# A change to a kernel

A Trainium2 kernel in raw Bass. Each change is traced through the code before it is run; then its result is given, and at the end why.

## The inputs

From the reference program:

~~~python
kernel_name = 'mk_recurrent_d1_jaxref_r8_3ca12a'
~~~

The reference program's inputs, by name, type and shape:

~~~text
L0_attn_x: float32 [8, 512, 128]
L0_attn_ln1_w: float32 [128]
L0_attn_ln1_b: float32 [128]
L0_attn_in_proj_w: float32 [644, 128]
L0_attn_conv_w: float32 [384, 4]
L0_attn_conv_b: float32 [384]
L0_attn_dt_bias: float32 [4]
L0_attn_A_log: float32 [4]
L0_attn_D: float32 [4]
L0_attn_norm_w: float32 [256]
L0_attn_out_proj_w: float32 [128, 256]
L0_attn_ln2_w: float32 [128]
L0_attn_ln2_b: float32 [128]
L0_attn_mlp_w1: float32 [512, 128]
L0_attn_mlp_b1: float32 [512]
L0_attn_mlp_w2: float32 [128, 512]
L0_attn_mlp_b2: float32 [128]
L0_ffn_n1_w: float32 [128]
L0_ffn_n2_w: float32 [128]
L0_ffn_wq: float32 [128, 128]
L0_ffn_wk: float32 [128, 128]
L0_ffn_wv: float32 [128, 128]
L0_ffn_wo: float32 [128, 128]
L0_ffn_qn_w: float32 [8]
L0_ffn_kn_w: float32 [8]
L0_ffn_gate_w: float32 [4, 128]
L0_ffn_e0_up: float32 [256, 128]
L0_ffn_e0_down: float32 [128, 256]
L0_ffn_e1_w1: float32 [256, 128]
L0_ffn_e1_w2: float32 [256, 128]
L0_ffn_e1_down: float32 [128, 256]
L0_ffn_e2_l1: float32 [256, 128]
L0_ffn_e2_l2: float32 [256, 256]
L0_ffn_e2_l3: float32 [256, 256]
L0_ffn_e2_l4: float32 [128, 256]
L0_ffn_e3_down: float32 [128, 128]
L0_ffn_e3_up: float32 [256, 128]
L0_ffn_e3_out: float32 [128, 256]
~~~

## The kernel

This version passes the check below. Parts that the changes do not touch are left out, as marked.

~~~python
from contextlib import ExitStack
import concourse.bass as bass
from concourse import mybir
F32 = mybir.dt.float32
F32R = mybir.dt.float32r
BF16 = mybir.dt.bfloat16
ALU = mybir.AluOpType
ACT = mybir.ActivationFunctionType
AX = mybir.AxisListType
P = 128
B, L, D = 8, 512, 128
T = L // P
NH, HP, NS = 4, 64, 64
DI = NH * HP
CONV = DI + 2 * NS
TAPS = 4
AH, HD = 16, 8
G = 4
E = 4
MASKED = 32
OC = D - MASKED
EPS = 1e-5
EPS_RMS = 1.1920929e-07
FMAX = 3.4028234663852886e38
NEG = -1e30
EXP_LN = "natural_log_exp_and_others"
UNIT = ((0, 512),), ((0, 512),), ((0, 384),), ((0, 384),), ((0, 256), (256, 128)), ((0, 256), (256, 128))
UNITS = len(UNIT)
MAX_AT = {e: 3 * UNITS + e for e in range(UNITS)}
LAST_MAX = max(MAX_AT)
TAP_AT = {0: (0, 2), 2: (0, 1), 4: (0, 0), 6: (1, 2), 8: (1, 1), 10: (1, 0)}
WEIGHTS_FROM = 5
DT_STEPS = 19
SIGMOID_AT = {5: (0, 1, 2), 11: (3, 4)}
JOIN_AT = {13: (0, 1), 15: (2,)}
XN_AT = {3: (0, 1), 4: (2, 3)}
STATS_AT = 9
NORM_AT = (11, 13, 17)
W_COLS = {}
_at = 0
for _name, _n in (("qkv", 3 * D), ("x", CONV), ("zdt", DI + NH), ("wo", OC), ("op", 2 * D),
                  ("gate", E), ("e0u", 256), ("e3a", 128), ("e2a", 256), ("w1", 512),
                  ("e3b", 256), ("e2b", 512), ("e2c", 512), ("e1a", 256), ("e1b", 256),
# ... lines 44 to 46 left out
W_TOTAL = _at
W_HEAD = W_COLS["zdt"][1]
V_LN1W, V_LN1B, V_N1W, V_LN2W, V_LN2B, V_N2W = range(6)
V_B1, V_NORM, V_CONVB, V_CONVW, V_DCH = 6, 10, 12, 15, 27
V_TOTAL = 29
R_DTB, R_ALOG, R_QN, R_KN, R_B2 = 0, 4, 8, 16, 24
R_TOTAL = 24 + D
def build(nc, x, weights, vectors, rows, consts, out):
    with ExitStack() as ctx:
        def sb(name, shape, dt=F32):
            return ctx.enter_context(nc.sbuf_tensor("sb_" + name, shape, dt))
        def ps(name, shape, dt=F32):
            return ctx.enter_context(nc.psum_tensor(name, shape, dt))
        per, lead, made = {}, {}, []
        def signal(name, per_round, ahead=0):
            sem = ctx.enter_context(nc.semaphore(name))
            per[sem.name], lead[sem.name] = per_round, ahead
            made.append(sem)
            return sem
        def at(sem, r, k):
            return (r + 2 + lead[sem.name]) * per[sem.name] + k
        W = sb("W", [P, W_TOTAL])
        vec = sb("vec", [P, V_TOTAL])
        row = sb("row", [P, R_TOTAL])
        cst = sb("cst", [P, 5 * P + 16])
        ident = cst[:, 0:P]
        upto = cst[:, P:2 * P]
        after = cst[:, 2 * P:3 * P]
        ones = cst[:, 3 * P:4 * P]
        future = cst[:, 4 * P:5 * P]
        before = cst[:, 5 * P:5 * P + 16].rearrange("p (e f) -> p e f", e=E)
        identb = sb("identb", [P, P], BF16)
        maskb = sb("maskb", [P, P], BF16)
        minus_half = sb("minus_half", [P, 8])
        eps = sb("eps", [P, 2])
        wqk = sb("wqk", [P, AH, HD])
        neg_a = sb("neg_a", [P, NH])
        diag_d = sb("diag_d", [P, 2, P])
        def w(name):
            a, b = W_COLS[name]
            return W[:, a:b]
        def w2(name, n):
            return w(name).rearrange("p (h n) -> p h n", n=n)
        xin = sb("xin", [P, T, D])
        xres = sb("xres", [P, T, D])
        xn = sb("xn", [P, T, D])
        xa = sb("xa", [P, T, D])
        xaT = sb("xaT", [P, L])
        xbT = sb("xbT", [P, L])
        st6 = sb("st6", [P, T, 6])
        mv = sb("mv", [P, T, 2])
        lnv = sb("lnv", [P, 8, T])
        ratio = sb("ratio", [P, T])
        qk = sb("qk", [P, T, 2, AH, HD])
# ... lines 101 to 116 left out
        cm = sb("cm", [P, L])
        xact = sb("xact", [P, 3, L])
        cT = sb("cT", [P, L])
        zraw = sb("zraw", [P, T, DI + NH])
        zs = zraw[:, :, 0:DI]
        sp = sb("sp", [P, 10, T, NH])
        dt = sb("dt", [P, T, NH])
        dta = sb("dta", [P, T, NH])
        dec = sb("dec", [P, 3, T, NH])
        es = sb("es", [P, 2, NH, P])
        cs = sb("cs", [P, T, 32])
# ... lines 128 to 135 left out
        wm = sb("wm", [P, 2, NH, P])
        xdt = sb("xdt", [P, 2, DI])
        xw = sb("xw", [P, 2, DI])
        btok = sb("btok", [P, 2, NS])
        hst = sb("hst", [P, DI])
        hdec = sb("hdec", [NS, DI])
        yc = sb("yc", [P, 2, DI])
        yz = sb("yz", [P, 2, DI])
        junk = sb("junk", [P, 2, DI])
        yss = sb("yss", [P, T])
        ry = sb("ry", [P, 3, T])
# ... lines 147 to 171 left out
        S_all = ps("S", [P, 4, L])
        S = [S_all[:, 2 * i:2 * i + 2, :] for i in range(2)]
        R = [ps(f"R{i}", [P, L]) for i in range(4)]
        def bank(i):
            return S_all[:, i, :]
        c_loaded = signal("c_loaded", 0)
        wh_loaded = signal("wh_loaded", 0)
        wt_loaded = signal("wt_loaded", 0)
        op_scaled = signal("op_scaled", 0)
        x_loaded = signal("x_loaded", 16, 1)
        xres_loaded = signal("xres_loaded", 16)
        c_moved = signal("c_moved", 16)
        m_moved = [signal(f"m_moved{g}", 4 * 16) for g in range(G)]
        out_stored = signal("out_stored", 16)
        last_silu = signal("last_silu", 0)
        last_join = signal("last_join", 0)
        last_stored = signal("last_stored", 0)
        pool_set = signal("pool_set", 0)
        dve_set = signal("dve_set", 0)
        act_set = signal("act_set", 0)
        pool_passed = signal("pool_passed", 0)
        dve_passed = signal("dve_passed", 0)
        sp_passed = signal("sp_passed", 0)
        made.clear()
        qkv_ps = signal("qkv_ps", T)
        xbc_ps = signal("xbc_ps", 3)
        z_ps = signal("z_ps", T)
        op_ps = signal("op_ps", 1)
        ot_ps = signal("ot_ps", G - 1)
        ot3_ps = signal("ot3_ps", 1)
        aoT_ps = signal("aoT_ps", 1)
        wo_ps = signal("wo_ps", 1)
        xfT_ps = signal("xfT_ps", 1)
        x1T_ps = signal("x1T_ps", 1)
        gate_ps = signal("gate_ps", 1)
        up_ps = signal("up_ps", 19)
        qkT_ps = signal("qkT_ps", 2 * G)
        s_ps = signal("s_ps", G * UNITS)
        mT_ps = signal("mT_ps", G // 2)
        e_ps = signal("e_ps", G * UNITS)
        pv_ps = signal("pv_ps", G * UNITS)
        cum_ps = signal("cum_ps", 1)
        csT_ps = signal("csT_ps", 1)
        seg_ps = signal("seg_ps", T)
        xt_ps = signal("xt_ps", T)
        y_ps = signal("y_ps", T)
        hn_ps = signal("hn_ps", T - 1)
        yT_ps = signal("yT_ps", T)
        mlp_ps = signal("mlp_ps", 1)
        moe_ps = signal("moe_ps", T)
        xaT_ps = signal("xaT_ps", 1, 1)
        pe_sems = made[:]
        made.clear()
        ry_sb = signal("ry_sb", 2)
        r2_sb = signal("r2_sb", 2)
        r3_sb = signal("r3_sb", 2)
        qkv_sb = signal("qkv_sb", T)
        sq_sb = signal("sq_sb", 1)
        xc_sb = signal("xc_sb", 3)
# ... lines 231 to 261 left out
        x2_sb = signal("x2_sb", 2)
        nqk_sb = signal("nqk_sb", 3)
        lo_sb = signal("lo_sb", 1)
        xf_sb = signal("xf_sb", 1)
        x1n_sb = signal("x1n_sb", 1)
        gate_sb = signal("gate_sb", 6)
        wts_sb = signal("wts_sb", 13)
        rec_sb = signal("rec_sb", 2)
        kT_sb = signal("kT_sb", G)
        conv_dve = signal("conv_dve", 2 * (TAPS - 1))
        mx_sb = signal("mx_sb", G * UNITS)
        mhl_sb = signal("mhl_sb", 2 * G)
        h1_sb = signal("h1_sb", 2)
        sv_sb = signal("sv_sb", 1)
        cs_sb = signal("cs_sb", 2)
        moe_sb = signal("moe_sb", T * E)
        gr_sb = signal("gr_sb", 1 + T)
        og_sb = signal("og_sb", 3)
        xn_sb = signal("xn_sb", 1)
        xdt_sb = signal("xdt_sb", T)
        gm_sb = signal("gm_sb", T)
        wm_sb = signal("wm_sb", T)
        yc_sb = signal("yc_sb", 2 * (T - 1))
        yz_sb = signal("yz_sb", T)
        h_sb = signal("h_sb", 1 + 2 * (T - 2))
        stat_sb = signal("stat_sb", 2, 1)
        xab_sb = signal("xab_sb", 1, 1)
        dve_sems = made[:]
        made.clear()
        x1b_sb = signal("x1b_sb", 1)
        qw_sb = signal("qw_sb", 1)
        conv_pool = signal("conv_pool", 2 * TAPS - 1)
        spa_sb = signal("spa_sb", 3)
        segr_sb = signal("segr_sb", 1)
        pm_sb = signal("pm_sb", G * UNITS)
        xw_sb = signal("xw_sb", T - 1)
        rn_sb = signal("rn_sb", 10, 1)
        dt_sb = signal("dt_sb", DT_STEPS)
        pool_sems = made[:]
        block = ctx.enter_context(nc.Block())
        def pair_of_exp(e):
            return e % 2 if e > LAST_MAX else 1
        def cols_of(u):
            return UNIT[u][-1][0] + UNIT[u][-1][1]
        def heads_of(u):
            return (0, 1) if u % 2 == 0 else (2, 3)
        @block.sync
        def _(sp_e):
# ... lines 310 to 319 left out
            def move_maxima(g):
                for j in range(4):
                    sp_e.dma_start(qT[32 * j + 24:32 * j + 26, g, :].bitcast(F32),
                                   mT[8 * (g % 2) + 2 * j:8 * (g % 2) + 2 * j + 2, g // 2, :].bitcast(F32))\
                        .then_inc(m_moved[g], 16)
            def rnd(r, tail, head, nxt):
# ... lines 326 to 329 left out
                if head:
                    sp_e.wait_ge(mT_sb, at(mT_sb, r, 1))
                    move_maxima(0)
                    move_maxima(1)
                    sp_e.wait_ge(y_ps, at(y_ps, r, 0))
                    sp_e.sem_inc(sp_passed, 1)
                    sp_e.wait_ge(conv_sb, at(conv_sb, r, 1))
                    sp_e.dma_start(cT[0:NS, :], xact[NS:2 * NS, 2, :]).then_inc(c_moved, 16)
                    sp_e.wait_ge(xn_sb, at(xn_sb, r, 1))
                    sp_e.sem_inc(sp_passed, 1)
# ... lines 340 to 344 left out
                    move_maxima(3)
                if tail and head:
                    sp_e.wait_ge(og_sb, at(og_sb, r, 3))
                    sp_e.dma_start(out[r].rearrange("(t p) c -> p t c", p=P), xres[:])\
                        .then_inc(out_stored, 16)
            rnd(-1, False, True, 1)
            with sp_e.Fori(0, B - 2) as r:
                rnd(r, True, True, r + 2)
            rnd(B - 2, True, True, B - 1)
            rnd(B - 1, True, False, None)
# ... lines 355 to 360 left out
        def _(pe):
            def mm(o, lhsT, rhs, start=True, stop=True):
                return pe.matmul(o, lhsT, rhs, start=start, stop=stop, skip_group_check=True)
            def transposes(o, src):
                for t in range(T):
                    i = pe.transpose(o[:, t * P:(t + 1) * P], src(t), ident)
                return i
            def prep_a(r):
                pe.wait_ge(xab_sb, at(xab_sb, r, 1))
                pe.wait_ge(seg_sb, at(seg_sb, r, T))
                transposes(R[1], lambda t: xa[:, t, :]).then_inc(xaT_ps, 1)
# ... lines 372 to 388 left out
            def max_scores(r, m):
                g, u = m // UNITS, m % UNITS
                if m == 3 * UNITS:
                    pe.wait_ge(dec_sb, at(dec_sb, r, 1))
                else:
                    pe.wait_ge(mx_sb, at(mx_sb, r, m))
                for at_col, n in UNIT[u]:
                    i = n // P - 1
                    for b in range(2):
                        j = 32 * heads_of(u + 1)[b]
                        mm(S[0][:, b, at_col:at_col + n], qT[j:j + 32, g, i * P:(i + 1) * P],
                           kT[j:j + 32, g, 0:n], at_col == 0, False)
            def mask_scores(r, m):
                u = m % UNITS
                first, ends = UNIT[u][0][1] - P, cols_of(u)
                for b in range(2):
                    o = mm(S[0][:, b, first:ends].rearrange("p (i n) -> p i n", n=P), identb[:],
                           maskb[:].unsqueeze(1).broadcast_to([P, (ends - first) // P, P]), False, True)
                o.then_inc(s_ps, 1)
            def turn_maxima(r, pair, o):
                pe.wait_ge(mhl_sb, at(mhl_sb, r, 4 * pair + 4))
                if pair:
                    pe.wait_ge(yz_sb, at(yz_sb, r, 1))
                for t in range(T):
                    i = pe.transpose(o[0:16, t * P:(t + 1) * P],
                                     mhl[:, t, 2 * pair:2 * pair + 2].rearrange("p g j x -> p (g j x)"), ident)
                i.then_inc(mT_ps, 1)
# ... lines 416 to 429 left out
            def exp_scores_of_four(r, e):
                g, u = e // UNITS, e % UNITS
                pe.wait_ge(p_sb, at(p_sb, r, e))
                if e == LAST_MAX + 1:
                    pe.wait_ge(mx_sb, at(mx_sb, r, G * UNITS))
                if u == 0:
                    pe.wait_ge(m_moved[g], at(m_moved[g], r, 64))
                for at_col, n in UNIT[u]:
                    for j in range(4):
                        o = mm(bank(j)[:, at_col:at_col + n], kT[32 * j:32 * j + 32, g, L - n:L - n + P],
                               qT[32 * j:32 * j + 32, g, L - n:L])
                o.then_inc(e_ps, 2)
            def weigh_values(r, e):
# ... lines 443 to 450 left out
                for at_col, n in UNIT[u]:
                    i = T - n // P
                    for j in range(4):
                        o = mm(R[0][32 * j:32 * j + 32, i * P:L], va[:, i, 4 * g + j, :],
                               pr[:, (e + j // 2) % 4, j % 2, at_col:at_col + n], i == 0, i == T - 1)
                o.then_inc(pv_ps, 2)
            def turn_values(r, g):
                pe.wait_ge(oT_sb, at(oT_sb, r, g + 1))
                pe.wait_ge(yz_sb, at(yz_sb, r, g + 1))
                if g == 0:
                    pe.wait_ge(mT_sb, at(mT_sb, r, 2))
                for t in range(T):
                    i = pe.transpose(R[3][:, t * P:(t + 1) * P], oT[:, g % 2, t * P:(t + 1) * P], ident)
                i.then_inc(ot_ps, 1)
            def cumulate(r):
                pe.wait_ge(dt_sb, at(dt_sb, r, DT_STEPS))
                pe.wait_ge(mx_sb, at(mx_sb, r, 3 * UNITS))
                flat = dta[:].rearrange("p c h -> p (c h)")
                for n, lhs in enumerate((upto, after, ones)):
                    i = mm(S[0][:, 0, 16 * n:16 * n + 16], lhs, flat)
                i.then_inc(cum_ps, 1)
            def turn_sums(r):
                pe.wait_ge(cs_sb, at(cs_sb, r, 2))
                pe.wait_ge(act_up, at(act_up, r, 17))
                pe.transpose(R[1][:, 0:P], cs[:].rearrange("p c k -> p (c k)"), ident).then_inc(csT_ps, 1)
            def segments(r, c):
# ... lines 477 to 486 left out
                else:
                    pe.wait_ge(h_sb, at(h_sb, r, 2 * c - 1))
                mm(R[1][:, :], seg_l[:, c, :], seg_r[:].rearrange("p h t -> p (h t)")).then_inc(seg_ps, 1)
            def scan_inputs(r, c):
                s = slice(c * P, (c + 1) * P)
                pe.wait_ge(conv_sb, at(conv_sb, r, 1))
                pe.wait_ge(c_moved, at(c_moved, r, 16))
                if c == 0:
                    pe.wait_ge(moe_sb, at(moe_sb, r, E))
                else:
                    pe.wait_ge(yT_sb, at(yT_sb, r, c))
                for n in range(3):
                    pe.transpose(R[2][:, n * P:(n + 1) * P], xact[:, n, s], ident)
                mm(R[2][:, 3 * P:4 * P], xact[:, 2, s], cT[:, s]).then_inc(xt_ps, 1)
            def scan_outputs(r, c):
                s = slice(c * P, (c + 1) * P)
                pe.wait_ge(xdt_sb, at(xdt_sb, r, c + 1))
                if c == 0:
                    pe.wait_ge(moe_sb, at(moe_sb, r, 2 * E))
                else:
                    pe.wait_ge(h_sb, at(h_sb, r, 2 * c - 1))
                    pe.wait_ge(ao_sb, at(ao_sb, r, 2 * c))
                    mm(R[3][:, DI:2 * DI], cT[:, s], hst[:], True, False)
                for n in range(2):
                    mm(R[3][:, n * P:(n + 1) * P], xact[:, n, s], diag_d[:, n, :], c == 0 and n == 0, False)
                pe.wait_ge(wm_sb, at(wm_sb, r, c + 1))
                for h in range(NH):
                    i = mm(R[3][:, h * HP:(h + 1) * HP], wm[:, c % 2, h, :],
                           xdt[:, c % 2, h * HP:(h + 1) * HP], False, True)
                i.then_inc(y_ps, 1)
            def new_state(r, c):
                pe.wait_ge(xw_sb, at(xw_sb, r, c + 1))
                pe.wait_ge(gm_sb, at(gm_sb, r, c + 1))
                pe.wait_ge(seg_sb, at(seg_sb, r, c + 1))
                mm(R[1][0:NS, 0:DI], btok[:, c % 2, :], xw[:, c % 2, :]).then_inc(hn_ps, 1)
            def turn_y(r, c):
                pe.wait_ge(yz_sb, at(yz_sb, r, c + 1))
                pe.wait_ge(gm_sb, at(gm_sb, r, c + 1))
                for n in range(2):
                    i = pe.transpose(R[2][:, n * P:(n + 1) * P], yz[:, c % 2, n * P:(n + 1) * P], ident)
                i.then_inc(yT_ps, 1)
            def ring_free(r, k):
                if k == 0:
                    pe.wait_ge(xfT_sb, at(xfT_sb, r, 1))
# ... lines 531 to 548 left out
            def up(r, k, name, n, src, ins=None):
                ring_free(r, k)
                if ins is not None:
                    pe.wait_ge(act_up, at(act_up, r, ins))
                if len(src) == 1:
                    lhs = [w(name)[:, n * P:(n + 1) * P]]
                else:
                    lhs = [w2(name, 256)[:, kk, n * P:(n + 1) * P] for kk in range(2)]
                for kk, (a, b) in enumerate(zip(lhs, src)):
                    i = mm(R[k % 4][:, :], a, b, kk == 0, kk == len(src) - 1)
                i.then_inc(up_ps, 1)
            def experts_down(r, t, head):
                ring_free(r, 22 + t)
                if t == 0:
                    pe.wait_ge(act_up, at(act_up, r, 17))
                    pe.wait_ge(h1_sb, at(h1_sb, r, 2))
                if t == 3 and head:
                    pe.wait_ge(segl_sb, at(segl_sb, r, 1 + T))
                for e, (h, name) in enumerate(((h0, "e0d"), (h1, "e1d"), (h2c, "e2d"), (h3b, "e3d"))):
                    for n in range(2):
                        i = mm(R[(22 + t) % 4][:, e * OC:(e + 1) * OC], h[:, n, t * P:(t + 1) * P],
                               w2(name, OC)[:, n, :], n == 0, n == 1)
                i.then_inc(moe_ps, 1)
            def project_x(r, n):
                pe.wait_ge(qkv_sb, at(qkv_sb, r, n + 1))
                mm(bank(n), w("x")[:, n * P:(n + 1) * P], xaT[:]).then_inc(xbc_ps, 1)
            def project_z(r, n):
                t = (3, 0, 1, 2)[n]
                if n == 0:
                    pe.wait_ge(qkv_sb, at(qkv_sb, r, T))
                else:
                    pe.wait_ge(xc_sb, at(xc_sb, r, n))
                mm(bank(t)[:, 0:DI + NH], xaT[:, t * P:(t + 1) * P], w("zdt")).then_inc(z_ps, 1)
            def project_qkv(r, t):
                mm(bank(t)[:, 0:3 * D], xbT[:, t * P:(t + 1) * P], w("qkv")).then_inc(qkv_ps, 1)
            def dense(o, n):
                for _ in range(n):
                    mm(o, ident, cst[:, 0:256])
            def stage_b(r, tail, head):
# ... lines 588 to 663 left out
                def m_group(g, part):
                    if head:
                        max_scores_of_four(r, g, part)
                        if not tail:
                            dense(R[0][:, 0:256], 4 if part == 0 else 3)
# ... lines 669 to 707 left out
                if tail:
# ... lines 709 to 711 left out
                    else:
                        pe.wait_ge(act_up, at(act_up, r, 12))
                    mm(R[19 % 4][:, :], w("e1b")[:, P:2 * P], xfT[:]).then_inc(up_ps, 1)
                if tail:
                    ring_free(r, 20)
# ... lines 717 to 740 left out
            def stage_a(r):
                scan_inputs(r, 0)
                for e in range(G * UNITS):
# ... lines 744 to 751 left out
                    if e == 2:
                        segments(r, 0)
                    if u == 0 and g > 0:
                        weigh_values(r, e - 2)
                        turn_y(r, g - 1)
                        if g == 1:
                            turn_maxima(r, 1, R[3])
                        segments(r, g)
                    if g == 0 and u == 3:
                        weigh_values(r, 0)
                    if u == 2 and g > 0:
                        weigh_values(r, e - 2)
                        turn_values(r, g - 1)
                        scan_inputs(r, g)
                    if u == 4:
# ... lines 767 to 771 left out
                        if 0 < g < T - 1:
                            new_state(r, g)
                    if g == 0 and u == 5:
                        new_state(r, 0)
                        weigh_values(r, 2)
                weigh_values(r, G * UNITS - 2)
                pe.wait_ge(xbT_sb, at(xbT_sb, r, 1))
                pe.wait_ge(p_sb, at(p_sb, r, G * UNITS))
                project_qkv(r, 0)
                turn_y(r, T - 1)
            for sem in pe_sems:
                pe.sem_inc(sem, per[sem.name])
            for sem in (op_ps, ot3_ps, aoT_ps, wo_ps, xfT_ps, x1T_ps, gate_ps, up_ps, mlp_ps, moe_ps):
                pe.sem_inc(sem, per[sem.name])
            pe.wait_ge(c_loaded, 48)
            pe.wait_ge(pool_set, 11)
            pe.wait_ge(dve_set, 13)
            pe.wait_ge(xab_sb, at(xab_sb, -2, 1))
            transposes(R[1], lambda t: xa[:, t, :]).then_inc(xaT_ps, 1)
            pe.wait_ge(wh_loaded, 16)
            pe.wait_ge(xbT_sb, at(xbT_sb, -1, 0))
            project_qkv(-1, 0)
            stage_b(-1, False, True)
            stage_a(-1)
            pe.wait_ge(wt_loaded, 16)
            pe.wait_ge(op_scaled, 2)
            with pe.Fori(0, B - 1) as r:
                stage_b(r, True, True)
                stage_a(r)
            stage_b(B - 1, True, False)
        @block.scalar
        def _(act):
            def evac_qkv(r):
                act.wait_ge(rn_sb, at(rn_sb, r, 0))
                act.wait_ge(lo_sb, at(lo_sb, r, 0))
                act.wait_ge(pv_ps, at(pv_ps, r, 0))
                for t in range(T):
                    act.wait_ge(qkv_ps, at(qkv_ps, r, t + 1))
                    act.activation(qk[:, t].rearrange("p a h d -> p (a h d)"), bank(t)[:, 0:2 * D], ACT.Copy,
                                   scale=ratio[:, t:t + 1])
                    act.activation(va[:, t, :, 0:HD],
                                   bank(t)[:, 2 * D:3 * D].rearrange("p (h d) -> p h d", h=AH),
                                   ACT.Copy, scale=ratio[:, t:t + 1]).then_inc(qkv_sb, 1)
            def evac_maxima(r, pair, o):
                act.wait_ge(mT_ps, at(mT_ps, r, pair + 1))
                for g in (2 * pair, 2 * pair + 1):
                    act.wait_ge(m_moved[g], at(m_moved[g], r, 0))
                act.activation(mT[:, pair, :], o[0:16, :], ACT.Copy).then_inc(mT_sb, 1)
            def evac_values(r, g):
                act.wait_ge(pv_ps, at(pv_ps, r, UNITS * (g + 1)))
                if g == 1:
                    act.wait_ge(ot3_ps, at(ot3_ps, r, 1))
                else:
                    act.wait_ge(ot_ps, at(ot_ps, r, g - 1 if g else 0))
                act.activation(oT[:, g % 2, :], R[0][:, :], ACT.Copy).then_inc(oT_sb, 1)
            def evac_y(r, c):
                act.wait_ge(yT_ps, at(yT_ps, r, c + 1))
                act.wait_ge(op_ps, at(op_ps, r, 1))
                act.activation(yT[:, :, c * P:(c + 1) * P], R[2][:, 0:DI].rearrange("p (n t) -> p n t", n=2),
                               ACT.Copy).then_inc(yT_sb, 1)
            def evac_a(r):
                act.wait_ge(xaT_ps, at(xaT_ps, r, 1))
                act.wait_ge(z_ps, at(z_ps, r, T))
                act.activation(xaT[:], R[1][:, :], ACT.Identity, bias=vec[:, V_LN1B:V_LN1B + 1],
                               scale=vec[:, V_LN1W:V_LN1W + 1]).then_inc(xaT_sb, 1)
            def evac_b(r):
                act.wait_ge(qkv_ps, at(qkv_ps, r, T))
                act.activation(xbT[:], R[1][:, :], ACT.Copy,
                               scale=vec[:, V_N1W:V_N1W + 1]).then_inc(xbT_sb, 1)
            def hidden(r, k, dst, func, bias=0.0):
                act.wait_ge(up_ps, at(up_ps, r, k + 1 if k < 15 else k))
                act.activation(dst, R[k % 4][:, :], func, bias=bias).then_inc(act_up, 1)
            def inverse_root(r, src, steps, sig, scale, which):
                act.activation(steps[:, 0, :], src, ACT.Ln, scale=scale,
                               bias=eps[:, which:which + 1]).then_inc(sig, 1)
                act.wait_ge(sig, at(sig, r, 1))
                act.activation(steps[:, 1, :], steps[:, 0, :], ACT.Exp, scale=-0.5).then_inc(sig, 1)
            def gate_exp(r):
                act.wait_ge(gate_sb, at(gate_sb, r, 6))
                act.wait_ge(wts_sb, at(wts_sb, r, 0))
                act.activation(gt[:, 5], gt[:, 4], ACT.Exp).then_inc(gexp_sb, 1)
            def evac_xc(r, n):
                act.wait_ge(xbc_ps, at(xbc_ps, r, n + 1))
                act.activation(xc[:, n, 3:L + 3], bank(n), ACT.Copy).then_inc(xc_sb, 1)
            def evac_z(r, n):
                t = (3, 0, 1, 2)[n]
                act.wait_ge(z_ps, at(z_ps, r, n + 1))
                act.activation(zraw[:, t, :], bank(t)[:, 0:DI + NH], ACT.Copy).then_inc(z_sb, 1)
            def stage_b(r, tail, head):
                if tail:
# ... lines 862 to 951 left out
                if head:
                    evac_maxima(r, 0, R[3])
                    act.wait_ge(conv_dve, at(conv_dve, r, 2 * (TAPS - 1)))
                    act.wait_ge(conv_pool, at(conv_pool, r, 2 * TAPS - 1))
                    act.wait_ge(y_ps, at(y_ps, r, 0))
                    act.wait_ge(c_moved, at(c_moved, r, 0))
                    act.activation(xact[:], cv[:], ACT.Silu).then_inc(conv_sb, 1)
                if tail:
                    act.wait_ge(h1_sb, at(h1_sb, r, 0))
                    act.wait_ge(y_ps, at(y_ps, r, 0))
                    hidden(r, 16, h1a[:, 0], ACT.Silu)
                    hidden(r, 17, h1a[:, 1], ACT.Silu)
# ... lines 964 to 967 left out
            def exponentiate(r, e):
                act.wait_ge(e_ps, at(e_ps, r, e + 1))
                act.wait_ge(pv_ps, at(pv_ps, r, e - 3))
                n = cols_of(e % UNITS)
                act.activation(pr[:, e % 4, :, 0:n], S[pair_of_exp(e)][:, :, 0:n], ACT.Exp).then_inc(p_sb, 1)
            def negative_exp(r):
                act.wait_ge(moe_sb, at(moe_sb, r, T * E))
                act.wait_ge(og_sb, at(og_sb, r, 0))
                act.activation(gs[:], x2[:], ACT.Exp, scale=-1.0).then_inc(gs_sb, 1)
            def square_y(r, c):
                act.wait_ge(yz_sb, at(yz_sb, r, c + 1))
                act.wait_ge(ry_sb, at(ry_sb, r, 1))
                act.wait_ge(yss_sb, at(yss_sb, r, c - 1))
                act.wait_ge(x2ss_sb, at(x2ss_sb, r, 1))
                act.activation(junk[:, c % 2, :], yz[:, c % 2, :], ACT.Square,
                               accum_out=yss[:, c:c + 1]).then_inc(yss_sb, 1)
            def stage_a(r, tail):
                act.preload_act_table_set(EXP_LN)
                act.wait_ge(cum_ps, at(cum_ps, r, 1))
                act.wait_ge(h_sb, at(h_sb, r, 0))
                act.wait_ge(yc_sb, at(yc_sb, r, 0))
                act.wait_ge(xw_sb, at(xw_sb, r, 0))
                act.activation(dec[:].rearrange("p a c h -> p (a c h)"), S[0][:, 0, 0:48],
# ... lines 991 to 1045 left out
        def _(dve):
            tt, ts, stt = dve.tensor_tensor, dve.tensor_scalar, dve.scalar_tensor_tensor
            def vcol(n):
                return vec[:, n:n + 1]
            def values(r, g, turned, done):
                view = R[3][:, :].rearrange("p (t j x) -> p t j x", t=T, j=4)
                dve.wait_ge(turned, at(turned, r, g + 1 if g < 3 else 1))
                dve.wait_ge(aoT_ps, at(aoT_ps, r, 1 if g < 3 else 0))
                dve.reciprocal(rden[:], view[:, :, :, HD]).then_inc(done, 1)
                dve.wait_ge(done, at(done, r, 2 * g + 1 if g < 3 else 1))
                tt(ao[:, :, 32 * g:32 * g + 32].rearrange("p t (j d) -> p t j d", j=4),
                   view[:, :, :, 0:HD], rden[:].unsqueeze(3).broadcast_to([P, T, 4, HD]),
                   ALU.mult).then_inc(done, 1)
            def maxima(r, m):
                g, u = m // UNITS, m % UNITS
                heads = heads_of(u) if g < 3 else heads_of(u + 1)
                found = S[u % 2 if g < 3 else 0]
                dve.wait_ge(s_ps, at(s_ps, r, m + 1))
                for at_col, n in UNIT[u]:
                    o = dve.tensor_reduce(mx[:, n // P - 1, g, heads[0]:heads[1] + 1],
                                          found[:, :, at_col:at_col + n], AX.X, ALU.max, negate=True)
                o.then_inc(mx_sb, 1)
            def split_maxima(r, g):
                dve.wait_ge(mx_sb, at(mx_sb, r, UNITS * (g + 1)))
                dve.wait_ge(mT_ps, at(mT_ps, r, g // 2 - 1))
                dve.tensor_copy(mhl[:, :, g, :, 0].bitcast(F32R), mx[:, :, g, :]).then_inc(mhl_sb, 1)
                dve.wait_ge(mhl_sb, at(mhl_sb, r, 2 * g + 1))
                tt(mhl[:, :, g, :, 1], mx[:, :, g, :], mhl[:, :, g, :, 0],
                   ALU.subtract).then_inc(mhl_sb, 1)
            def conv_tap(r, n, k):
                if k == TAPS - 2:
                    dve.wait_ge(conv_act, at(conv_act, r, n + 1))
                else:
                    dve.wait_ge(conv_dve, at(conv_dve, r, (TAPS - 1) * n + 2 - k))
                stt(out=cv[:, n], in0=xc[:, n, k:k + L], scalar=vcol(V_CONVW + TAPS * n + k), in1=cv[:, n],
                    op0=ALU.mult, op1=ALU.add).then_inc(conv_dve, 1)
            def stats(r):
                dve.wait_ge(x_loaded, at(x_loaded, r, 16))
                for t in range(T):
                    i = dve.bn_stats(st6[:, t, :], xin[:, t, :])
                i.then_inc(stat_sb, 1)
                dve.wait_ge(stat_sb, at(stat_sb, r, 1))
                dve.sem_inc(dve_passed, 1)
                for t in range(T):
                    i = dve.bn_aggr(mv[:, t, :], st6[:, t, :])
                i.then_inc(stat_sb, 1)
            def norms(r):
                dve.wait_ge(rn_sb, at(rn_sb, r, 8))
                dve.wait_ge(xaT_ps, at(xaT_ps, r, 0))
                for t in range(T):
                    i = ts(xa[:, t, :], xin[:, t, :], mv[:, t, 0:1], lnv[:, 5, t:t + 1],
                           ALU.subtract, ALU.mult)
                i.then_inc(xab_sb, 1)
# ... lines 1099 to 1164 left out
            def step_ratio(r):
                dve.wait_ge(spe_sb, at(spe_sb, r, 1))
                dve.wait_ge(dt_sb, at(dt_sb, r, 0))
                ts(sp[:, 3], sp[:, 2], 2.0, None, ALU.add).then_inc(rec_sb, 1)
                yield
                dve.wait_ge(rec_sb, at(rec_sb, r, 1))
                dve.reciprocal(sp[:, 4], sp[:, 3]).then_inc(rec_sb, 1)
                yield
            def stage_b(r, tail, head):
# ... lines 1174 to 1225 left out
                for a in range(2):
                    if head:
                        parts = tokqk[:, :, a, :, 0:2 * HD * (1 + a)]
                        dve.tensor_copy(
                            parts.rearrange("p t h (n d) -> p t h n d", d=HD)[:, :, :, ::1 + a].bitcast(F32R),
                            sq[:, :, a].unsqueeze(3).broadcast_to([P, T, AH, 2, HD])).then_inc(nqk_sb, 1)
                if head:
                    dve.wait_ge(nqk_sb, at(nqk_sb, r, 3))
# ... lines 1234 to 1275 left out
                for t in range(T):
                    if tail:
                        dve.wait_ge(moe_ps, at(moe_ps, r, t + 1))
                        for e in range(E):
                            if e:
                                dve.wait_ge(moe_sb, at(moe_sb, r, E * t + e))
                            else:
                                dve.wait_ge(wts_sb, at(wts_sb, r, 13))
                            stt(out=x2[:, t, MASKED:D], in0=R[(22 + t) % 4][:, e * OC:(e + 1) * OC],
                                scalar=wts[:, t, e:e + 1], in1=x2[:, t, MASKED:D],
                                op0=ALU.mult, op1=ALU.add).then_inc(moe_sb, 1)
                    if head and t < 2:
                        maxima(r, MAX_AT[t])
            def sums_in_parts(r):
                total = S[0][:, 0, 0:T * NH].rearrange("p (c h) -> p c h", h=NH).unsqueeze(2)\
                    .broadcast_to([P, T, 2, NH])
                parts = cs[:, :, 0:16].rearrange("p c (x y h) -> p c x y h", x=2, y=2)
                dve.wait_ge(dec_sb, at(dec_sb, r, 1))
                dve.wait_ge(csT_ps, at(csT_ps, r, 0))
                dve.tensor_copy(parts[:, :, :, 0].bitcast(F32R), total).then_inc(cs_sb, 1)
                dve.wait_ge(cs_sb, at(cs_sb, r, 1))
                tt(parts[:, :, :, 1], total, parts[:, :, :, 0], ALU.subtract).then_inc(cs_sb, 1)
            def sigmoid(r, step):
                if step == 0:
                    dve.wait_ge(gs_sb, at(gs_sb, r, 1))
                    ts(gs[:], gs[:], 1.0, None, ALU.add).then_inc(gr_sb, 1)
                else:
                    dve.wait_ge(gr_sb, at(gr_sb, r, 1))
                    dve.reciprocal(gs[:, step - 1, :], gs[:, step - 1, :]).then_inc(gr_sb, 1)
            def join(r, step):
                if step == 0:
                    dve.wait_ge(gr_sb, at(gr_sb, r, 1 + T))
                    tt(gs[:], x2[:], gs[:], ALU.mult).then_inc(og_sb, 1)
                elif step == 1:
                    dve.wait_ge(sv_sb, at(sv_sb, r, 1))
                    dve.wait_ge(og_sb, at(og_sb, r, 1))
                    tt(gs[:], x1[:], gs[:], ALU.mult).then_inc(og_sb, 1)
                else:
                    dve.wait_ge(og_sb, at(og_sb, r, 2))
                    dve.wait_ge(xres_loaded, at(xres_loaded, r, 16))
                    tt(xres[:], gs[:], xres[:], ALU.add).then_inc(og_sb, 1)
            def scan_products(r, c):
                dve.wait_ge(xt_ps, at(xt_ps, r, c + 1))
                dve.wait_ge(dt_sb, at(dt_sb, r, DT_STEPS))
                dve.wait_ge(y_ps, at(y_ps, r, c - 1))
                dve.wait_ge(xw_sb, at(xw_sb, r, c - 1 if c >= 2 else 0))
                dve.wait_ge(hn_ps, at(hn_ps, r, c - 1 if c >= 2 else 0))
                tt(xdt[:, c % 2, :].rearrange("p (h d) -> p h d", h=NH),
                   R[2][:, 0:DI].rearrange("p (h d) -> p h d", h=NH),
                   dt[:, c, :].unsqueeze(2).broadcast_to([P, NH, HP]), ALU.mult).then_inc(xdt_sb, 1)
                dve.tensor_copy(btok[:, c % 2, :], R[2][:, DI:DI + NS])
                tt(gm[:, c % 2, :], R[2][:, 3 * P:4 * P], upto, ALU.mult).then_inc(gm_sb, 1)
            def scan_weights(r, c):
                dve.wait_ge(seg_sb, at(seg_sb, r, c + 1))
                dve.wait_ge(gm_sb, at(gm_sb, r, c + 1))
                dve.wait_ge(y_ps, at(y_ps, r, c - 1))
                stt(out=wm[:, c % 2], in0=es[:, c % 2], scalar=1.0,
                    in1=gm[:, c % 2, :].unsqueeze(1).broadcast_to([P, NH, P]),
                    op0=ALU.min, op1=ALU.mult).then_inc(wm_sb, 1)
            def scan_combine(r, c):
                dve.wait_ge(y_ps, at(y_ps, r, c + 1))
                dve.wait_ge(zs_sb, at(zs_sb, r, 1))
                dve.wait_ge(yT_ps, at(yT_ps, r, c - 1))
                dve.wait_ge(yss_sb, at(yss_sb, r, c - 1))
                if c == 0:
                    y = R[3][:, 0:DI]
                else:
                    tt(yc[:, 0, :].rearrange("p (h d) -> p h d", h=NH),
                       R[3][:, DI:2 * DI].rearrange("p (h d) -> p h d", h=NH),
                       dec[:, 0, c, :].unsqueeze(2).broadcast_to([P, NH, HP]), ALU.mult)\
                        .then_inc(yc_sb, 1)
                    dve.wait_ge(yc_sb, at(yc_sb, r, 2 * c - 1))
                    tt(yc[:, 1, :], R[3][:, 0:DI], yc[:, 0, :], ALU.add).then_inc(yc_sb, 1)
                    dve.wait_ge(yc_sb, at(yc_sb, r, 2 * c))
                    y = yc[:, 1, :]
                tt(yz[:, c % 2, :], y, zraw[:, c, 0:DI], ALU.mult).then_inc(yz_sb, 1)
            def scan_state(r, c):
                dve.wait_ge(hn_ps, at(hn_ps, r, c + 1))
                if c == 0:
                    dve.tensor_copy(hst[0:NS, :], R[1][0:NS, 0:DI]).then_inc(h_sb, 1)
                else:
                    tt(hdec[:].rearrange("p (h d) -> p h d", h=NH),
                       hst[0:NS, :].rearrange("p (h d) -> p h d", h=NH),
                       dec[0:NS, 2, c, :].unsqueeze(2).broadcast_to([NS, NH, HP]),
                       ALU.mult).then_inc(h_sb, 1)
                    dve.wait_ge(h_sb, at(h_sb, r, 2 * c))
                    tt(hst[0:NS, :], R[1][0:NS, 0:DI], hdec[:], ALU.add).then_inc(h_sb, 1)
            def stage_a(r, tail):
                dve.wait_ge(rn_sb, at(rn_sb, r, 0))
                for e in range(G * UNITS):
                    g, u = e // UNITS, e % UNITS
                    if u == 5:
                        scan_combine(r, g)
                    if e in MAX_AT and e > 1:
                        maxima(r, MAX_AT[e])
                        if MAX_AT[e] % UNITS == UNITS - 1:
                            split_maxima(r, MAX_AT[e] // UNITS)
                    if u == 2 and g >= 1:
                        values(r, g - 1, ot_ps, ao_sb)
                    if u == (2 if g else 1):
                        scan_products(r, g)
                    if u == (3 if g else 2):
                        scan_weights(r, g)
                    if u == 5 and g < T - 1:
                        scan_state(r, g)
                    for t in XN_AT.get(e, ()):
# ... lines 1382 to 1403 left out
            dve.tensor_reduce(seg_low[:], by_part[:, :, 0:8], AX.X, ALU.add).then_inc(dve_set, 1)
            dve.tensor_reduce(seg_high[:], by_part[:, :, 8:16], AX.X, ALU.add, negate=True).then_inc(dve_set, 1)
            dve.wait_ge(dve_set, 4)
            dve.tensor_reduce(seg_sums[:, 0:1], seg_low[:], AX.X, ALU.add).then_inc(dve_set, 1)
            dve.tensor_reduce(seg_sums[:, 1:2], seg_high[:], AX.X, ALU.add, negate=True).then_inc(dve_set, 1)
            dve.tensor_reduce(sp[:, 0], by_part[:, :, 0:16].rearrange("p c (m h) -> p c h m", h=NH),
                              AX.X, ALU.add).then_inc(dve_set, 1)
            dve.wait_ge(dve_set, 7)
            dve.tensor_reduce(seg_head[:], sp[:, 0].rearrange("p c h -> p h c"), AX.X,
                              ALU.add).then_inc(dve_set, 1)
            ts(wqk[:], row[:, R_QN:R_QN + HD].unsqueeze(1).broadcast_to([P, AH, HD]), HD ** -0.5, None,
               ALU.mult).then_inc(dve_set, 1)
            dve.wait_ge(dve_set, 9)
            tt(wqk[:], wqk[:], row[:, R_KN:R_KN + HD].unsqueeze(1).broadcast_to([P, AH, HD]),
               ALU.mult).then_inc(dve_set, 1)
            for n in range(2):
                ts(diag_d[:, n, :], ident, vcol(V_DCH + n), None, ALU.mult).then_inc(dve_set, 1)
            dve.wait_ge(act_set, 1)
            ts(neg_a[:], neg_a[:], -1.0, None, ALU.mult).then_inc(dve_set, 1)
            norms(-2)
            dve.wait_ge(dve_set, 13)
            stage_b(-1, False, True)
            dve.wait_ge(wt_loaded, 16)
            for n in range(2):
                ts(w2("op", D)[:, n, :], w2("op", D)[:, n, :], vcol(V_NORM + n), None,
                   ALU.mult).then_inc(op_scaled, 1)
            stage_a(-1, False)
            with dve.Fori(0, B - 1) as r:
                stage_b(r, True, True)
                stage_a(r, True)
            stage_b(B - 1, True, False)
            dve.wait_ge(sv_sb, at(sv_sb, B - 1, 1))
            dve.wait_ge(xres_loaded, at(xres_loaded, B - 1, 16))
            for t in range(T):
                dve.wait_ge(last_silu, t + 1)
                tt(gs[:, t, :], x1[:, t, :], gs[:, t, :], ALU.mult).then_inc(last_join, 1)
# ... lines 1440 to 1442 left out
        def _(pool):
# ... lines 1444 to 1475 left out
            def stage_b(r, tail, head):
                if head:
                    pool.wait_ge(sq_sb, at(sq_sb, r, 1))
                    tt(qk[:, :, 0].rearrange("p t h d -> p t (h d)"), qk[:, :, 0].rearrange("p t h d -> p t (h d)"),
                       wqk[:].rearrange("p h d -> p (h d)").unsqueeze(1).broadcast_to([P, T, D]),
                       ALU.mult).then_inc(qw_sb, 1)
                    pool.wait_ge(lo_sb, at(lo_sb, r, 1))
                    pool.sem_inc(pool_passed, 1)
                    pool.wait_ge(z_sb, at(z_sb, r, T))
                    pool.sem_inc(pool_passed, 1)
                    pool.wait_ge(dt_sb, at(dt_sb, r, 0))
                    tt(sp[:, 0], zraw[:, :, DI:DI + NH],
                       row[:, R_DTB:R_DTB + NH].unsqueeze(1).broadcast_to([P, T, NH]),
                       ALU.add).then_inc(spa_sb, 1)
                    pool.wait_ge(spa_sb, at(spa_sb, r, 1))
                    pool.sem_inc(pool_passed, 1)
                    ts(sp[:, 1], sp[:, 0], 0.0, 2.0, ALU.max, ALU.mult).then_inc(spa_sb, 1)
                    pool.wait_ge(spa_sb, at(spa_sb, r, 2))
                    tt(sp[:, 1], sp[:, 1], sp[:, 0], ALU.subtract).then_inc(spa_sb, 1)
                if tail:
                    pool.wait_ge(x1n_sb, at(x1n_sb, r, 1))
                    pool.sem_inc(pool_passed, 1)
                    tt(x1[:], x1[:], row[:, R_B2:R_B2 + D].unsqueeze(1).broadcast_to([P, T, D]),
                       ALU.add).then_inc(x1b_sb, 1)
                if head:
                    pool.wait_ge(xc_sb, at(xc_sb, r, 3))
                    pool.sem_inc(pool_passed, 1)
                    pool.wait_ge(conv_sb, at(conv_sb, r, 0))
                    pool.sem_inc(pool_passed, 1)
                    n = 2
                    ts(cv[:, n], xc[:, n, 3:3 + L], vec[:, V_CONVW + 4 * n + 3:V_CONVW + 4 * n + 4],
                       vec[:, V_CONVB + n:V_CONVB + n + 1], ALU.mult, ALU.add).then_inc(conv_pool, 1)
                    for i, k in enumerate((2, 1, 0)):
                        tap = V_CONVW + 4 * n + k
                        if i:
                            pool.wait_ge(conv_pool, at(conv_pool, r, 2 * i + 1))
                            pool.sem_inc(pool_passed, 1)
                        ts(cm[:], xc[:, n, k:k + L], vec[:, tap:tap + 1], 0.0, ALU.mult,
                           ALU.add).then_inc(conv_pool, 1)
                        pool.wait_ge(conv_pool, at(conv_pool, r, 2 * i + 2))
                        tt(cv[:, n], cv[:, n], cm[:], ALU.add).then_inc(conv_pool, 1)
                    time_steps(r)
# ... lines 1518 to 1548 left out
            def stage_a(r, tail):
# ... lines 1550 to 1552 left out
                tt(seg_r[:], seg_v[:].unsqueeze(1).broadcast_to([P, NH, P]),
                   seg_head[:].unsqueeze(2).broadcast_to([P, NH, P]), ALU.mult).then_inc(segr_sb, 1)
                for e in range(G * UNITS):
                    g, u = e // UNITS, e % UNITS
# ... lines 1557 to 1588 left out
            pool.memset(cs[:], 0.0).then_inc(pool_set, 1)
            pool.memset(cT[:], 0.0).then_inc(pool_set, 1)
            pool.memset(hst[:], 0.0).then_inc(pool_set, 1)
            for step in range(3):
                first_norms(-2, step)
# ... lines 1594 to 1606 left out
def kernel(**inputs):
# ... lines 1608 to 1612 left out
    def halves(m, n):
        return np.concatenate([m[i * P:(i + 1) * P] for i in range(n)], axis=1)
# ... lines 1615 to 1638 left out
    def cols(v, n=1):
        return v.reshape(n, P).T
# ... lines 1641 to 1646 left out
    at = np.arange(P)
# ... lines 1648 to 1654 left out
    aps = [nc.dram_tensor(n, v.shape, mybir.dt.from_np(v.dtype), kind="ExternalInput").ap()
           for n, v in arrays.items()]
    out = nc.dram_tensor("out", (B, L, D), F32, kind="ExternalOutput").ap()
# ... lines 1658 to 1661 left out
~~~

## The check

Each version is built for the chip and then run in the instruction-level simulator with its race detector on. The run must end, and the outputs must be finite and agree with the reference within bounds. A version can fail by a data race, a semaphore race, a deadlock, NaN or inf, wrong values, a read of memory that it has not written, or a refusal by the build. The simulator fills memory that was never written with NaN and refuses most reads of bytes that still belong to an earlier tile.

## Change 1, to the kernel above

~~~diff
--- before.py
+++ after.py
@@ -82,6 +82,8 @@
         wqk = sb("wqk", [P, AH, HD])
         neg_a = sb("neg_a", [P, NH])
         diag_d = sb("diag_d", [P, 2, P])
+        drow = sb("drow", [P, DI])
+        xd = sb("xd", [P, DI])
         def w(name):
             a, b = W_COLS[name]
             return W[:, a:b]
@@ -188,6 +190,8 @@
         last_stored = signal("last_stored", 0)
         pool_set = signal("pool_set", 0)
         dve_set = signal("dve_set", 0)
+        drow_ps = signal("drow_ps", 0)
+        drow_set = signal("drow_set", 0)
         act_set = signal("act_set", 0)
         pool_passed = signal("pool_passed", 0)
         dve_passed = signal("dve_passed", 0)
@@ -212,6 +216,7 @@
         pv_ps = signal("pv_ps", G * UNITS)
         cum_ps = signal("cum_ps", 1)
         csT_ps = signal("csT_ps", 1)
+        yi_ps = signal("yi_ps", T - 1)
         seg_ps = signal("seg_ps", T)
         xt_ps = signal("xt_ps", T)
         y_ps = signal("y_ps", T)
@@ -274,6 +279,7 @@
         h1_sb = signal("h1_sb", 2)
         sv_sb = signal("sv_sb", 1)
         cs_sb = signal("cs_sb", 2)
+        xd_sb = signal("xd_sb", T)
         moe_sb = signal("moe_sb", T * E)
         gr_sb = signal("gr_sb", 1 + T)
         og_sb = signal("og_sb", 3)
@@ -281,7 +287,7 @@
         xdt_sb = signal("xdt_sb", T)
         gm_sb = signal("gm_sb", T)
         wm_sb = signal("wm_sb", T)
-        yc_sb = signal("yc_sb", 2 * (T - 1))
+        yc_sb = signal("yc_sb", 1 + 2 * (T - 1))
         yz_sb = signal("yz_sb", T)
         h_sb = signal("h_sb", 1 + 2 * (T - 2))
         stat_sb = signal("stat_sb", 2, 1)
@@ -506,13 +512,11 @@
                 else:
                     pe.wait_ge(h_sb, at(h_sb, r, 2 * c - 1))
                     pe.wait_ge(ao_sb, at(ao_sb, r, 2 * c))
-                    mm(R[3][:, DI:2 * DI], cT[:, s], hst[:], True, False)
-                for n in range(2):
-                    mm(R[3][:, n * P:(n + 1) * P], xact[:, n, s], diag_d[:, n, :], c == 0 and n == 0, False)
+                    mm(R[3][:, DI:2 * DI], cT[:, s], hst[:], True, False).then_inc(yi_ps, 1)
                 pe.wait_ge(wm_sb, at(wm_sb, r, c + 1))
                 for h in range(NH):
                     i = mm(R[3][:, h * HP:(h + 1) * HP], wm[:, c % 2, h, :],
-                           xdt[:, c % 2, h * HP:(h + 1) * HP], False, True)
+                           xdt[:, c % 2, h * HP:(h + 1) * HP], c == 0 and h == 0, True)
                 i.then_inc(y_ps, 1)
             def new_state(r, c):
                 pe.wait_ge(xw_sb, at(xw_sb, r, c + 1))
@@ -786,6 +790,10 @@
             pe.wait_ge(c_loaded, 48)
             pe.wait_ge(pool_set, 11)
             pe.wait_ge(dve_set, 13)
+            for n in range(2):
+                i = mm(R[0][:, n * P:(n + 1) * P], ones, diag_d[:, n, :])
+            i.then_inc(drow_ps, 1)
+            pe.wait_ge(drow_set, 1)
             pe.wait_ge(xab_sb, at(xab_sb, -2, 1))
             transposes(R[1], lambda t: xa[:, t, :]).then_inc(xaT_ps, 1)
             pe.wait_ge(wh_loaded, 16)
@@ -1332,22 +1340,26 @@
                 stt(out=wm[:, c % 2], in0=es[:, c % 2], scalar=1.0,
                     in1=gm[:, c % 2, :].unsqueeze(1).broadcast_to([P, NH, P]),
                     op0=ALU.min, op1=ALU.mult).then_inc(wm_sb, 1)
+                tt(xd[:], R[2][:, 0:DI], drow[:], ALU.mult).then_inc(xd_sb, 1)
             def scan_combine(r, c):
-                dve.wait_ge(y_ps, at(y_ps, r, c + 1))
                 dve.wait_ge(zs_sb, at(zs_sb, r, 1))
                 dve.wait_ge(yT_ps, at(yT_ps, r, c - 1))
                 dve.wait_ge(yss_sb, at(yss_sb, r, c - 1))
-                if c == 0:
-                    y = R[3][:, 0:DI]
-                else:
-                    tt(yc[:, 0, :].rearrange("p (h d) -> p h d", h=NH),
-                       R[3][:, DI:2 * DI].rearrange("p (h d) -> p h d", h=NH),
-                       dec[:, 0, c, :].unsqueeze(2).broadcast_to([P, NH, HP]), ALU.mult)\
-                        .then_inc(yc_sb, 1)
-                    dve.wait_ge(yc_sb, at(yc_sb, r, 2 * c - 1))
-                    tt(yc[:, 1, :], R[3][:, 0:DI], yc[:, 0, :], ALU.add).then_inc(yc_sb, 1)
+                skip = xd[:]
+                dve.wait_ge(xd_sb, at(xd_sb, r, c + 1))
+                if c > 0:
+                    dve.wait_ge(yi_ps, at(yi_ps, r, c))
+                    for h in range(NH):
+                        hs = slice(h * HP, (h + 1) * HP)
+                        i = stt(out=yc[:, 0, hs], in0=R[3][:, DI + h * HP:DI + (h + 1) * HP],
+                                scalar=dec[:, 0, c, h:h + 1], in1=xd[:, hs], op0=ALU.mult, op1=ALU.add)
+                    i.then_inc(yc_sb, 1)
                     dve.wait_ge(yc_sb, at(yc_sb, r, 2 * c))
-                    y = yc[:, 1, :]
+                    skip = yc[:, 0, :]
+                dve.wait_ge(y_ps, at(y_ps, r, c + 1))
+                tt(yc[:, 1, :], R[3][:, 0:DI], skip, ALU.add).then_inc(yc_sb, 1)
+                dve.wait_ge(yc_sb, at(yc_sb, r, 2 * c + 1))
+                y = yc[:, 1, :]
                 tt(yz[:, c % 2, :], y, zraw[:, c, 0:DI], ALU.mult).then_inc(yz_sb, 1)
             def scan_state(r, c):
                 dve.wait_ge(hn_ps, at(hn_ps, r, c + 1))
@@ -1420,7 +1432,10 @@
                 ts(diag_d[:, n, :], ident, vcol(V_DCH + n), None, ALU.mult).then_inc(dve_set, 1)
             dve.wait_ge(act_set, 1)
             ts(neg_a[:], neg_a[:], -1.0, None, ALU.mult).then_inc(dve_set, 1)
+            dve.wait_ge(drow_ps, 1)
+            dve.tensor_copy(drow[:], R[0][:, 0:DI]).then_inc(drow_set, 1)
             norms(-2)
+            dve.wait_ge(drow_set, 1)
             dve.wait_ge(dve_set, 13)
             stage_b(-1, False, True)
             dve.wait_ge(wt_loaded, 16)
~~~

### Trace

1. The diff, in order.
   - Adds SBUF `drow` and `xd`, each [P, 256] fp32, 1 KiB per partition.
   - Adds `drow_ps` and `drow_set` with per-round 0, before the PE list starts.
   - Adds `yi_ps` with per-round T - 1 = 3 to the PE list.
   - Adds `xd_sb` with per-round 4 to the DVE list; `yc_sb` grows from 6 to 7 per round.
   - `scan_outputs`: the two `diag_d` matmuls go; the `cT`/`hst` matmul increments `yi_ps`; the start flag moves to head 0 of c = 0. Bank R[3].
   - PE prologue: two matmuls of `ones` with `diag_d` into R[0], then `drow_ps`, then a wait on `drow_set`.
   - `scan_weights`: adds `xd = R[2][:, 0:DI] * drow`.
   - `scan_combine`: the `y_ps` wait moves below a new loop of four instructions that read R[3][:, DI:2*DI]; c = 0 now passes through `yc[:, 1, :]`.
   - DVE prologue: copies R[0] to `drow`, with a wait on `drow_set`.

2. Space. Growth is 2 KiB per partition. The widths in `W_COLS` are partly left out, so the total cannot be formed. The two buffers are small and no printed line puts the kernel near the limit.

3. Does the prologue deadlock? PE waits `c_loaded` 48, `pool_set` 11, `dve_set` 13. On the DVE, `wait_ge(dve_set, 9)` is followed by `wqk` (10), two `diag_d` (11, 12) and `neg_a` (13), all before `wait_ge(drow_ps, 1)`. PE therefore reaches its matmuls without the DVE's later code. The printed Pool memsets precede `first_norms(-2, step)`, and `norms(-2)` comes after the copy. PE's wait on `drow_set` 1 is met by that copy, which needs only `drow_ps`. The chain is DVE to PE to DVE to PE, with no cycle in the printed lines.

4. Is `drow` right? `ones.T @ diag_d[:, n, :]` sums each column of a diagonal matrix, so each row holds the D values of channels n*128 to n*128 + 127, provided that `ones` is a block of ones, as its use for totals in `cumulate` implies. Both matmuls start a group in R[0]; the second clears written bits, not the first one's data, so 256 finished columns remain. PE does not touch R[0] again before `drow_set`. The DVE waits for `drow_set` before the first `scan_weights`. Written before read.

5. Semaphore counts.
   - `yi_ps`: PE's start loop adds 3, which is `at(yi_ps, -1, 0)` = 1 * 3 + 0. Round -1 adds one for c = 1, 2, 3, reaching 6; the waits are 4, 5, 6.
   - `xd_sb`: base 4 at round -1 and waits 5 to 8, one increment per `scan_weights`. The DVE start increments are in left-out lines, as for its other semaphores.
   - `yc_sb`: c = 0 increments once and waits `2 * 0 + 1` = 1. c = 1 increments to 2, waits 2, increments to 3, waits 3. c = 3 ends on 6 and 7. The total of 7 equals the new constant. ScalarE's `act.wait_ge(yc_sb, at(yc_sb, r, 0))` is then met by the whole of the previous round.

6. Does `xd` read R[2] while it still holds x? `scan_inputs` places the transposes of `xact` chunks 0 and 1 in columns 0 to 255, and `scan_products` waited on `xt_ps` for the same c earlier on the DVE. The next printed writer, `turn_y`, waits `yz_sb` c + 1, and that product follows the `xd_sb` wait on the DVE. The single `xd` buffer is read at u == 5 and rewritten at the next chunk's u == 3, or at u == 2 for chunk 0 of the next round. Each reader's completion is waited through `yc_sb` before that. No overlap here.

7. Operands. The new `scalar_tensor_tensor` has one PSUM tensor, an SBUF tensor and a [P, 1] fp32 scalar `dec[:, 0, c, h:h + 1]`. The `xd` product has one PSUM input. Both are legal on VectorE, and all outputs are SBUF.

8. Written bits in R[3]. At c = 0, head 0 writes columns 0 to 63 with start and clears the bank's bits; heads 1 to 3 find clear bits and overwrite. At c = 1 the state matmul on columns 256 to 511 has start True and clears the whole bank, so all four heads overwrite columns 0 to 255. No stale sum is added, even though the removed `diag_d` matmuls formerly wrote first. The arithmetic is y_intra + (dec * y_inter + x * D), the old sum in a new order.

9. What did the moved `y_ps` wait protect? Before, every DVE read of R[3] in `scan_combine` came after `y_ps` c + 1, hence after the last head matmul. Now for c = 1 the reads of `R[3][:, DI + h * HP:DI + (h + 1) * HP]` follow only `zs_sb`, `yT_ps`, `yss_sb`, `xd_sb` and `yi_ps`.
   PE's order in `scan_outputs(r, 1)` is: the state matmul with `yi_ps`, `pe.wait_ge(wm_sb, at(wm_sb, r, 2))`, then four head matmuls into `R[3][:, h * HP:(h + 1) * HP]`, the last with `y_ps`. R[3] is [P, 512] fp32, 2 KiB per partition, one bank over all four quadrants.

10. Can anything order the head matmuls against the four new reads? In one direction, the reads would have to wait for `y_ps` 2; that wait stands after them. None of their waits implies it: `yT_ps` at c - 1 = 0 concerns earlier chunks, and `xd_sb` is the DVE's own. In the other direction, the heads would have to wait on `yc_sb` or something after it. Their only wait after the state matmul is `wm_sb` 2, which `scan_weights` increments at u == 3, before the reads at u == 5. So with `yi_ps` and `wm_sb` both satisfied, PE writes columns 0 to 255 of R[3] while the DVE may read columns 256 to 511 of the same bank and quadrants. The call site of `scan_outputs` is left out, but neither function's body has an order that the site could supply: the PE instructions follow one another, and no DVE wait intervenes.

11. Do disjoint columns excuse this? The bytes differ, so no value is mixed under a byte-level view. The Trainium skill's PSUM page states that a TensorE write and a VectorE access to one bank and quadrant at once raise a collision, disjoint columns included, and that colliding reads mostly return wrong data. The access is thus an unordered bank conflict, at r = -1, c = 1 first, and again at c = 2 and 3 and in every later round.

12. The second half of `scan_combine`. `tt(yc[:, 1, :], R[3][:, 0:DI], skip, ALU.add)` follows `y_ps` c + 1, so it reads finished heads. After chunks 0 to 2, R[3]'s next writers, `turn_values` and pair 1 of `turn_maxima`, wait on `yz_sb`, which follows that read. These hold.

13. Weighing. The prologue, counts, lifetimes, operands and arithmetic close. The remaining fault is the early read of R[3] beside the head matmuls, which no semaphore separates in either direction. It is certain as a missing order and only possible as an actual overlap in time; a detector that compared bytes alone would let it through. The forecast is a data race, in the form of a PSUM bank conflict between TensorE and VectorE in R[3] at the second chunk of the first round.

Verdict before the run: it fails with a data race (chance of passing: 25 in 100).

### Result

The version failed with a data race.

~~~text
PsumBankConflict: PSUM bank conflict (core 0): DVE READ(R3) and the earlier PE WRITE(R3) both use PSUM bank 7, partitions 0-31, and nothing orders them: the earlier instruction is PE instruction #287 and engine DVE is only synchronized with PE instructions through #283.
Prior Instruction I-627 :  PE Matmult out=[dt.float32@R3_set+192:[[512, 128], [1, 64]]] in=[dt.float32@sb_xdt_set+448:[[512, 128], [1, 64]], dt.float32@sb_wm_set+896:[[1024, 128], [1, 128]]] start_tensor_calc=False stop_tensor_calc=True tile_size=(128, 128) tile_position=(0, 0)  update:S[y_ps]++1
Current Instruction I-2860 : DVE TensorScalarPtr wait:S[yi_ps]>=4 out=[dt.float32@sb_yc_set:[[512, 128], [1, 64]]] in=[dt.float32@R3_set+256:[[512, 128], [1, 64]], dt.float32@sb_dec_set+4:[[48, 128], [1, 1]], dt.float32@sb_xd_set:[[256, 128], [1, 64]]] op0=AluOpType.mult reverse0=False op1=AluOpType.add reverse1=False apply_transpose=False is_tensor_scalar_addr=False is_scalar_tensor_tensor=True is_tensor_tensor_scan=False negate_second_output=False 
~~~

## Trying a fix

Steps 9 to 11 found it. `I-627` (`R3+192`, PE #287) is head 3; `I-2860` (`R3+256`) is the first new read, synchronized only through #283. The `y_ps` wait must precede that loop; making PE wait on `yc_sb` instead would add a dependency through left-out call sites.

~~~diff
--- before.py
+++ after.py
@@ -1346,4 +1346,5 @@
                 dve.wait_ge(yT_ps, at(yT_ps, r, c - 1))
                 dve.wait_ge(yss_sb, at(yss_sb, r, c - 1))
+                dve.wait_ge(y_ps, at(y_ps, r, c + 1))
                 skip = xd[:]
                 dve.wait_ge(xd_sb, at(xd_sb, r, c + 1))
@@ -1357,5 +1358,4 @@
                     dve.wait_ge(yc_sb, at(yc_sb, r, 2 * c))
                     skip = yc[:, 0, :]
-                dve.wait_ge(y_ps, at(y_ps, r, c + 1))
                 tt(yc[:, 1, :], R[3][:, 0:DI], skip, ALU.add).then_inc(yc_sb, 1)
                 dve.wait_ge(yc_sb, at(yc_sb, r, 2 * c + 1))
~~~

Every read of R[3] in `scan_combine` now follows `y_ps` c + 1, so all four heads are finished; later PE writers wait for `yz_sb`. No count or space changes, and the `yi_ps` wait becomes redundant. `y_ps` never depends on the new sums of the same chunk, so no cycle arises. The skip product on the DVE stays. Left-out users of R[2] remain the main risk, a small one. Chance of passing: 91 in 100.

The patched version passed the check.

The pass confirms that `y_ps` ahead of the loop supplies the missing order; the patched version was not run on a chip. The patch cures the fault. It gives up the early read of the state half beside the heads and keeps the skip product on the DVE. `yi_ps`, with its increment and wait, is now redundant and could go. The passing run shows no fault from users of R[2].

## Why change 1 failed

The deciding rule, in the message and the Trainium skill's PSUM page, is that accesses of two engines must be ordered per bank and quadrant, not per byte. Before the change, the `y_ps` wait at the top of `scan_combine` put every read of R[3] there after the chunk's last head matmul.

A chip would be exposed too: that page says overlapping accesses raise `PSUM_COLLISION` and mostly give wrong reads, disjoint columns included. Not run on a chip.

The trace in hindsight. Step 10 decided it: neither the reads' waits nor the heads' waits order the two. Steps 5 and 9 hold as well.

Step 13 left open whether the detector compares bytes alone; the message names the bank and its partitions, so it does not. The failing run reached chunk 1 of the first round, so the prologue of steps 3 and 4 did not hang. The patched version keeps `drow` and `xd`, and its pass settles the space left open in step 2, as well as `xd_sb`, whose start increments in step 5 rested on left-out lines. Step 10 goes too far in saying that no call site could supply an order: a DVE wait, between `scan_weights` and `scan_combine`, on a PE increment after the heads would have, and part of that code is left out. The message, with #283, shows that there was none. The patched run showed no second fault.

To carry over. When a wait is moved so that one engine accesses part of a PSUM tile earlier, list every access to that bank and quadrant by another of TensorE, VectorE and ScalarE that may run at the same time, reads and disjoint columns included, and find the chain of waits that orders each against it, in either direction.
